# A change to a kernel

A Trainium2 kernel in raw Bass. Each change is traced through the code before it is run; then its result is given, and at the end why.

## The inputs

From the reference program:

~~~python
kernel_name = 'mk_lm_tower_d1_tok_ids512_r4_9d927a'
~~~

The reference program's inputs, by name, type and shape:

~~~text
x: int32 [2, 2048]
L0_tok_weight: float32 [64, 128]
L0_tok_end_ids: int32 [2]
L0_attn_Wq: float32 [8, 16]
L0_attn_Wk: float32 [8, 16]
L0_attn_Wv: float32 [8, 16, 16]
L0_attn_Wm: float32 [128, 128]
L0_ffn_ln_g: float32 [128]
L0_ffn_ln_b: float32 [128]
L0_ffn_w_r: float32 [8, 128]
L0_ffn_b_r: float32 [8]
L0_ffn_W1: float32 [8, 128, 512]
L0_ffn_b1: float32 [8, 512]
L0_ffn_W2: float32 [8, 512, 128]
L0_ffn_b2: float32 [8, 128]
~~~

## The kernel

This version passes the check below. Parts that the changes do not touch are left out, as marked.

~~~python
from contextlib import ExitStack
import numpy as np
import concourse.bass as bass
from concourse import mybir
F32 = mybir.dt.float32
F32R = mybir.dt.float32r
BF16 = mybir.dt.bfloat16
I32 = mybir.dt.int32
ALU = mybir.AluOpType
ACT = mybir.ActivationFunctionType
AX = mybir.AxisListType
P = 128
B, T, D = 2, 2048, 128
SYM = 64
STATES = 3
CLS = STATES * SYM
ROWS = B * CLS
NT = ROWS // P
H, HD = 8, 16
HA = HD + 1
VB = 2 * HA
LOW = 32
KR = LOW + B * H
Q_HI, Q_LO = 2 * LOW, 3 * LOW
E, DH = 8, 512
FT = DH // P
J = T // P
EPS = 1e-5
HALF = 64
PAIRS = H // 2
# ... lines 31 to 35 left out
def build(nc, x, weight, end_ids, columns, wv, wm, b_r, w1, ffn_columns, w2, out):
    ctx = ExitStack()
    with ctx:
        def sb(name, shape, dt=F32):
            return ctx.enter_context(nc.sbuf_tensor(name, shape, dt))
        def sem(name):
            return ctx.enter_context(nc.semaphore(name))
        ps = ctx.enter_context(nc.psum_tensor("ps", [P, 8, BANK], F32))
        x_i = sb("x_i", [P, B, J], I32)
        ends_i = sb("ends_i", [P, 2], I32)
        emb = sb("emb", [SYM, D])
# ... lines 47 to 50 left out
        wm_sb = sb("wm_sb", [P, D])
# ... lines 52 to 59 left out
        ident = sb("ident", [P, P])
        pick = sb("pick", [P, E], F32R)
        head_of_row = sb("head_of_row", [P, H])
        batch_of_row = sb("batch_of_row", [P, B])
# ... lines 64 to 73 stand in the diff
        warm = sb("warm", [P, 1])
        warm2 = sb("warm2", [P, 1])
        x_f = sb("x_f", [P, B, J])
        x_b = sb("x_b", [P, B * J], BF16)
        ends_f = sb("ends_f", [P, 2])
        code0 = sb("code0", [P, B, J])
        code = sb("code", [P, B, J])
        no_end = sb("no_end", [P, B, J])
        local = sb("local", [P, B, J])
# ... lines 83 to 89 stand in the diff
        carry = sb("carry", [P, B])
        count_row = sb("count_row", [B * STATES, 2, SYM])
        is_absent = sb("is_absent", [B * STATES, SYM])
        penalty = sb("penalty", [B * STATES, STATES, SYM], BF16)
        cls_row = sb("cls_row", [B * J, P], BF16)
# ... lines 95 to 97 left out
        gather = sb("gather", [SYM, 4, SYM])
        stats = sb("stats", [P, NT, 6])
        mv = sb("mv", [P, NT, 2])
        var = sb("var", [P, 2, NT])
        rstd = sb("rstd", [P, 2, NT])
        xn = sb("xn", [P, 2, D])
        xn_t = sb("xn_t", [P, 2 * P])
        xn_twice = sb("xn_twice", [P, STATES, 2, SYM])
        h0 = sb("h0", [P, NT, D])
        u_h0 = sb("u_h0", [P, NT, D])
        kq_cols = sb("kq_cols", [P, 4, LOW])
# ... lines 109 to 114 stand in the diff
        base_shift = sb("base_shift", [P, NT])
        prob = sb("prob", [P, PAIRS, STATES, ROWS])
# ... lines 117 to 119 left out
        hot_sym = (prob_flat[:, SYM * B * J // 2:SYM * B * J].bitcast(BF16)
# ... lines 121 to 124 left out
        rden = sb("rden", [P, NT, PAIRS, 2])
        heads = sb("heads", [P, NT, PAIRS, 2, HD])
        heads_t = sb("heads_t", [P, NT, P])
        h1 = sb("h1", [P, NT, D])
# ... lines 129 to 154 left out
        base = w1_flat[:, 2 * FT * ROWS:2 * FT * ROWS + ROWS].rearrange("p (t d) -> p t d", t=NT)
# ... lines 156 to 159 left out
        emb_in = sem("emb_in")
        cols_in = sem("cols_in")
        wv_in = sem("wv_in")
        small_in = sem("small_in")
# ... lines 164 to 170 left out
        select_ready = sem("select_ready")
        diag_ready = sem("diag_ready")
        key_zero = sem("key_zero")
        gather_ready = sem("gather_ready")
        h0_done = sem("h0_done")
        h0_ready = sem("h0_ready")
        var_ready = sem("var_ready")
        rstd_ready = sem("rstd_ready")
# ... lines 179 to 184 stand in the diff
        kq_zero = sem("kq_zero")
        kq_ready = sem("kq_ready")
        row_masks = sem("row_masks")
        query_zero = sem("query_zero")
        batch_rows = sem("batch_rows")
# ... lines 190 to 196 stand in the diff
        square_ready = sem("square_ready")
        near_ready = sem("near_ready")
        neart_done = sem("neart_done")
# ... lines 200 to 205 stand in the diff
        carry_done = sem("carry_done")
        hot_ready = sem("hot_ready")
        countrow_done = sem("countrow_done")
        countrow_ready = sem("countrow_ready")
        penalty_ready = sem("penalty_ready")
        keyrow_done = sem("keyrow_done")
        key_split = sem("key_split")
        count_done = sem("count_done")
        cls_ready = sem("cls_ready")
        clsrow_done = sem("clsrow_done")
        clsrow_ready = sem("clsrow_ready")
        v_ready = sem("v_ready")
        o_done = sem("o_done")
        base_coef = sem("base_coef")
        u_ready = sem("u_ready")
        headst_done = sem("headst_done")
        headst_ready = sem("headst_ready")
# ... lines 223 to 228 stand in the diff
        hn_ready = sem("hn_ready")
        hnt_done = sem("hnt_done")
# ... lines 231 to 259 left out
        dve_step = sem("dve_step")
        BK_H0, BK_XNT, BK_QV, BK_CNT, BK_CHAIN = 4, 5, 6, 7, 3
        BK_QUERY, BK_KEY = 4, 3
        DIRECT_BANKS = (0, 1)
# ... lines 264 to 269 stand in the diff
        HOT_STEPS = HT * J // HOT_RUN
        Y_GROUPS = B * J // 2
        OUTPUTS = [(0, 1), (1, 1)] + [(g, 2) for g in range(2, Y_GROUPS - 2, 2)] + [(Y_GROUPS - 2, 1), (Y_GROUPS - 1, 1)]
        SMALL = 3
        def heads_parts(i):
# ... lines 275 to 280 stand in the diff
            return ps[:, TURNED_BANKS[n % 3], 0:ROWS]
        block = ctx.enter_context(nc.Block())
        @block.sync
        def _(sp):
            sp.dma_start(x_i[:], x.rearrange("b (p j) -> p b j", p=P)).then_inc(x_in, 16)
            sp.dma_start(emb[:], weight).then_inc(emb_in, 16)
# ... lines 287 to 305 left out
        def _(pool):
            n = 0
            def step(ins):
                nonlocal n
                n += 1
                ins.then_inc(pool_step, 1)
            def settle():
                pool.wait_ge(pool_step, n)
# ... lines 314 to 326 left out
            step(G.affine_select(out=head_mask[:], in_=head_mask[:], compare_op=ALU.is_ge, fill=0.0,
                                 base=0, pattern=[[-HD, H]], channel_multiplier=1))
# ... lines 329 to 335 stand in the diff
            step(G.memset(batch_sel[:, 1], 0.0))
# ... lines 337 to 348 stand in the diff
                                     channel_multiplier=1))
                settle()
# ... lines 351 to 359 stand in the diff
            G.memset(gate[:], 0.0).then_inc(gate_zero, 1)
            pool.wait_ge(var_ready, 1)
            G.tensor_tensor(rstd[:, 1, 0:2], var[:, 1, 0:2], neg_half[:, 0:2], ALU.pow).then_inc(rstd_ready, 1)
            def low_w1(e):
                pool.wait_ge(w1_hi_ready, e + 1)
                G.tensor_tensor(w1_lo[:, e], w1_f[:, e], w1_hi[:, e].bitcast(F32), ALU.subtract).then_inc(w1_lo_ready, 1)
            def roots(i):
                for k in (1, 0):
# ... lines 368 to 377 stand in the diff
            def sum_up(e):
                pool.wait_ge(term_ready, e + 1)
# ... lines 380 to 387 left out
        def _(act):
            act.dma_start(ends_i[:], end_ids.to_broadcast([P, 2])).then_inc(end_in, 16)
            act.dma_start(cols[:], columns).then_inc(cols_in, 16)
            for dst, src in ((wm_sb[:], wm), (br_row[:], b_r.to_broadcast([P, E])), (ffn_cols[:], ffn_columns)):
                act.dma_start(dst, src).then_inc(small_in, 16)
            act.wait_ge(ident_ready, 2)
            nc.scalar.activation(warm[:], iota_part[:], ACT.Exp, scale=-1.0)
            act.wait_ge(query_zero, 1)
# ... lines 396 to 404 stand in the diff
            def squares(n):
                k, st = n // STATES, n % STATES
                act.wait_ge(turned_done, n + 1)
                nc.scalar.activation(prob[:, k, st], turned_bank(n), ACT.Square, scale=0.5).then_inc(square_ready, 1)
            def spread_near(i):
                act.wait_ge(closest_ready, PAIRS * (i + 1))
                nc.scalar.activation(near[:, i], closest[:, i].unsqueeze(2).to_broadcast([P, H, SYM]), ACT.Square,
                                     scale=0.5).then_inc(near_ready, 1)
            def exps(i, k):
                act.wait_ge(shift_ready, i * PAIRS + k + 1)
                p = prob[:, k, :, tile(i)]
# ... lines 416 to 440 stand in the diff
                squares(n)
            spread_near(1)
            for n in range(9, 12):
                squares(n)
# ... lines 445 to 463 stand in the diff
            nc.scalar.activation(warm2[:], iota_part[:], ACT.Gelu)
            act.wait_ge(small_in, 16 * SMALL)
# ... lines 466 to 491 left out
        def _(dve):
            n = 0
            def step(ins):
                nonlocal n
                n += 1
                ins.then_inc(dve_step, 1)
            def settle():
                dve.wait_ge(dve_step, n)
# ... lines 500 to 507 left out
            V.tensor_reduce(batch_of_row[:], ident[:].rearrange("p (j b h) -> p b j h", b=B, h=H), AX.XY,
                            ALU.add).then_inc(row_masks, 1)
            settle()
            for s, k in ((1, 1), (2, 0)):
# ... lines 512 to 522 stand in the diff
                                        op0=ALU.is_equal, op1=ALU.max))
            settle()
            step(V.tensor_scalar(no_end[:], code[:], 0.0, None, ALU.is_equal))
            settle()
# ... lines 527 to 538 stand in the diff
            settle()
            step(V.tensor_scalar(total_none[:], total_row[:], 0.0, None, ALU.is_equal))
            settle()
            V.tensor_tensor_scan(carry_row[:, 0:P][:, ::-1], total_none[:, ::-1], total_row[:, ::-1], 0.0,
                                 ALU.mult, ALU.add).then_inc(carry_ready, 1)
            def moments(src, i, st, m):
                step(V.bn_stats(st[:, i], src))
# ... lines 546 to 579 stand in the diff
                                ALU.mult).then_inc(xn_ready, 1)
# ... lines 581 to 583 left out
            V.tensor_scalar(kq_cols[:, 0:2, 0:B * H].rearrange("p g (b h) -> p g b h", b=B),
                            head_mask[:].unsqueeze(1).unsqueeze(1).to_broadcast([P, 2, B, H]), wk_col, None,
                            ALU.mult).then_inc(kq_ready, 1)
            V.tensor_scalar(kq_cols[:, 2:4, 0:H], head_mask[:].unsqueeze(1).to_broadcast([P, 2, H]), wq_col, None,
                            ALU.mult).then_inc(kq_ready, 1)
            dve.wait_ge(wv_in, 16)
            V.tensor_tensor(wv_diag[:].rearrange("p (h e) -> p h e", h=H), wv_rows[:].unsqueeze(1).to_broadcast([P, H, HD]),
# ... lines 591 to 614 stand in the diff
            V.tensor_copy(keys_hl[0:KR], key_rows[0:KR]).then_inc(key_split, 1)
# ... lines 616 to 621 stand in the diff
                                head_of_row[:, 2 * k:2 * k + 2].unsqueeze(1).unsqueeze(3).to_broadcast(pair),
                                ALU.mult).then_inc(side_ready, 1)
            def closest_keys(i, k):
                n = i * PAIRS + k
                dve.wait_ge(direct_done, n + 1)
                V.tensor_reduce(closest[:, i, 2 * k:2 * k + 2],
                                direct_bank(n).rearrange("p (s m c) -> p m s c", s=STATES, m=2), AX.XY, ALU.min,
                                apply_absolute_value=True).then_inc(closest_ready, 1)
            def shift(i, k):
                dve.wait_ge(square_ready, STATES * (k + 1))
                dve.wait_ge(neart_done, i + 1)
# ... lines 633 to 667 stand in the diff
                     .rearrange("p k (b m e) -> p b k m e", b=B, m=2))
                rows = ((0, P, i // 2),) if i != 1 else ((0, HALF, 0), (HALF, P, 1))
                for a, z, b in rows:
                    step(V.reciprocal(rden[a:z, i], o[a:z, b, :, :, HD]))
                settle()
                for a, z, b in rows:
                    V.tensor_tensor(heads[a:z, i], o[a:z, b, :, :, 0:HD], rden[a:z, i].unsqueeze(3)
# ... lines 675 to 683 stand in the diff
            def double_norm(i):
                dve.wait_ge(rstd3_ready, 2 * i + 1)
                V.tensor_scalar(hn[:, i], h1[:, i], mv3[:, i, 0:1], rstd3[:, i, 1:2], ALU.subtract, ALU.mult).then_inc(hn_ready, 1)
            def split_rows(i):
                c = slice(i * P, (i + 1) * P)
                dve.wait_ge(hnt_ready, i + 1)
                V.tensor_copy(hn_hi[:, c], hn_t[:, c]).then_inc(hn_split, 1)
                dve.wait_ge(hn_split, 2 * i + 1)
                V.tensor_tensor(hn_lo[:, c], hn_t[:, c], hn_hi[:, c].bitcast(F32), ALU.subtract).then_inc(hn_split, 1)
            def read_logits(i):
                dve.wait_ge(logit_done, i + 1)
                V.tensor_tensor(logit[:, i], ps[:, ROUTE_BANKS[i], P:P + E], br_row[:], ALU.add).then_inc(logit_read, 1)
            def base_rows(i):
                dve.wait_ge(rstd3_ready, 2 * i + 2)
                step(V.tensor_scalar(w_ln[:, i], h1[:, i], mv3[:, i, 0:1], rstd3[:, i, 0:1], ALU.subtract, ALU.mult))
# ... lines 699 to 752 stand in the diff
            V.tensor_tensor(shifted[:], logit[:], top[:].to_broadcast([P, NT, E]), ALU.subtract).then_inc(shifted_ready, 1)
            pairs = [P, NT, E, E]
            other = logit[:].unsqueeze(2).to_broadcast(pairs)
# ... lines 756 to 811 left out
            for n, (a, z) in enumerate(((0, 2), (2, 3))):
# ... lines 813 to 815 left out
                V.tensor_tensor(tab[:, a:z, 1], ps[:, a:z, 0:D], tab[:, a:z, 0].bitcast(F32), ALU.subtract).then_inc(table_ready, 1)
            for g in range(Y_GROUPS):
                dve.wait_ge(y_hi, g + 1)
                dst = y[:, g * 2 // J, g * 2 % J:g * 2 % J + 2]
                V.tensor_tensor(dst, ps[:, (g + NT) % 8, :].rearrange("p (j k d) -> p j k d", j=2, k=2)[:, :, 1], dst,
                                ALU.add).then_inc(y_ready, 1)
# ... lines 822 to 866 stand in the diff
                for st in range(STATES):
# ... lines 868 to 877 stand in the diff
                if n >= 2:
                    pe.wait_ge(closest_ready, n - 1)
                M(direct_bank(n), query_side[:, tile(i)],
                  key_side[:, :, 2 * k:2 * k + 2].rearrange("p s m c -> p s (m c)"), start=True,
# ... lines 882 to 890 stand in the diff
                  start=True, stop=True).then_inc(turned_done, 1)
            def turn_near(i):
                pe.wait_ge(near_ready, i + 1)
                if i == 0:
                    pe.wait_ge(key_split, 2)
# ... lines 896 to 901 left out
            def weighted(i, k):
                pe.wait_ge(prob_ready, i * PAIRS + k + 1)
                if i == 0 and k == 0:
                    pe.wait_ge(clsrow_ready, 1)
                    pe.wait_ge(v_ready, B + B * STATES)
                if k == 0 and i >= 2:
                    pe.wait_ge(heads_ready, heads_parts(i - 2))
                for st in range(STATES):
                    mm = M(ps[:, O_BANKS[i % 2], k * P:(k + 1) * P], prob[:, k, st, tile(i)], v_cnt[:, st, k],
                           start=(st == 0), stop=(st == STATES - 1))
                mm.then_inc(o_done, 1)
            def turn_back(i):
# ... lines 914 to 928 stand in the diff
                    pe.wait_ge(logit_read, 1)
                nc.tensor.transpose(ps[:, ROUTE_BANKS[i], 0:P], hn[:, i], ident[:]).then_inc(hnt_done, 1)
            def route(i):
                pe.wait_ge(hnt_ready, i + 1)
                M(ps[:, ROUTE_BANKS[i], P:P + E], hn_t[:, i * P:(i + 1) * P], wr_t, start=True, stop=True).then_inc(logit_done, 1)
# ... lines 934 to 946 left out
            weighted(1, 1)
            turn_back(0)
            weighted(1, 2)
# ... lines 950 to 966 stand in the diff
                if k >= 4:
# ... lines 968 to 1076 left out
~~~

## The check

Each version is built for the chip and then run in the instruction-level simulator with its race detector on. The run must end, and the outputs must be finite and agree with the reference within bounds. A version can fail by a data race, a semaphore race, a deadlock, NaN or inf, wrong values, a read of memory that it has not written, or a refusal by the build. The simulator fills memory that was never written with NaN and refuses most reads of bytes that still belong to an earlier tile.

## Change 1, to the kernel above

~~~diff
--- before.py
+++ after.py
@@ -64,10 +64,11 @@
         half_of_row = sb("half_of_row", [P, 2])
         iota_part = sb("iota_part", [P, 1])
         iota_row = sb("iota_row", [P, SYM], BF16)
-        iota_code = sb("iota_code", [P, B * STATES])
+        iota_code = sb("iota_code", [P, STATES])
         hot_id = sb("hot_id", [P, HT])
         head_mask = sb("head_mask", [P, H])
         batch_sel = sb("batch_sel", [B * STATES, 8, B, H], BF16)
+        own_batch = sb("own_batch", [B * STATES, B])
         state_absent = sb("state_absent", [B * STATES, STATES])
         before = sb("before", [P, E, E])
         neg_half = sb("neg_half", [P, NT])
@@ -83,7 +84,7 @@
         final = sb("final", [P, B, J])
         state = sb("state", [P, B, J])
         cls = sb("cls", [P, B, J])
-        hot_code = sb("hot_code", [P, B * J, B * STATES], BF16)
+        hot_code = sb("hot_code", [P, J, B, STATES], BF16)
         total_row = sb("total_row", [B, P])
         total_none = sb("total_none", [B, P])
         carry_row = sb("carry_row", [B, P + 1])
@@ -109,6 +110,8 @@
         keys_hl = sb("keys_hl", [P, STATES, SYM], F32R)
         key_side = sb("key_side", [P, STATES, H, SYM], F32R)
         query_side = sb("query_side", [P, ROWS], F32R)
+        count = sb("count", [P, B * STATES])
+        v_rows = sb("v_rows", [P, STATES * D])
         count_half = sb("count_half", [P, B * STATES, 2])
         v_cnt = sb("v_cnt", [P, STATES, PAIRS, P])
         base_scale = sb("base_scale", [P, NT])
@@ -179,6 +182,7 @@
         var3_ready = sem("var3_ready")
         rstd3_ready = sem("rstd3_ready")
         xn_ready = sem("xn_ready")
+        xf_ready = sem("xf_ready")
         xnt_done = sem("xnt_done")
         xnt_ready = sem("xnt_ready")
         twice_ready = sem("twice_ready")
@@ -190,7 +194,10 @@
         queryrow_done = sem("queryrow_done")
         query_split = sem("query_split")
         value_zero = sem("value_zero")
+        xb_ready = sem("xb_ready")
+        moments_done = sem("moments_done")
         side_ready = sem("side_ready")
+        last_side = sem("last_side")
         direct_done = sem("direct_done")
         closest_ready = sem("closest_ready")
         turned_done = sem("turned_done")
@@ -200,6 +207,7 @@
         shift_ready = sem("shift_ready")
         prob_ready = sem("prob_ready")
         v_done = sem("v_done")
+        values_copied = sem("values_copied")
         total_ready = sem("total_ready")
         total_done = sem("total_done")
         carry_ready = sem("carry_ready")
@@ -223,6 +231,7 @@
         heads_ready = sem("heads_ready")
         att_done = sem("att_done")
         att_read = sem("att_read")
+        h1_ready = sem("h1_ready")
         base_ready = sem("base_ready")
         baset_done = sem("baset_done")
         baset_ready = sem("baset_ready")
@@ -264,6 +273,7 @@
         TURNED_BANKS = (2, 4, 5)
         NEAR_BANKS = (3, 2, 1)
         O_BANKS = (7, 6)
+        CHAIN_BANKS = (3, 0, 3)
         ROUTE_BANKS = (4, 5, 4)
         TILE_COLS = (slice(0, P), slice(P, 2 * P), slice(HALF, HALF + P))
         HOT_RUN = J // 2
@@ -275,6 +285,8 @@
             return (1, 3, 4)[i]
         def tile(i):
             return slice(i * P, (i + 1) * P)
+        def att_bank(i):
+            return CHAIN_BANKS[i]
         def direct_bank(n):
             return ps[:, DIRECT_BANKS[n % 2], 0:CLS * 2]
         def turned_bank(n):
@@ -329,7 +341,7 @@
             settle()
             G.affine_select(out=head_mask[:], in_=head_mask[:], compare_op=ALU.is_ge, fill=0.0,
                             base=HD - 1, pattern=[[HD, H]], channel_multiplier=-1).then_inc(mask_ready, 1)
-            G.iota(iota_code[:], pattern=[[1, B * STATES]], base=0, channel_multiplier=0,
+            G.iota(iota_code[:], pattern=[[1, STATES]], base=0, channel_multiplier=0,
                    allow_small_or_imprecise_dtypes=True).then_inc(iota_ready, 1)
             step(G.memset(neg_half[:], -0.5))
             step(G.memset(batch_sel[:, 0], 1.0))
@@ -337,12 +349,17 @@
             step(G.memset(batch_sel[:, 2], 1.0))
             step(G.memset(batch_sel[:, 3:8], 0.0))
             step(G.memset(state_absent[:], 0.0))
+            step(G.memset(own_batch[:], 1.0))
             step(G.memset(before[:], 1.0))
             settle()
             step(G.affine_select(out=batch_sel[:, 0:3, 0], in_=batch_sel[:, 0:3, 0], compare_op=ALU.is_ge, fill=0.0,
                                  base=STATES - 1, pattern=[[0, 3], [0, H]], channel_multiplier=-1))
             step(G.affine_select(out=batch_sel[:, 0:3, 1], in_=batch_sel[:, 0:3, 1], compare_op=ALU.is_ge, fill=0.0,
                                  base=-STATES, pattern=[[0, 3], [0, H]], channel_multiplier=1))
+            step(G.affine_select(out=own_batch[:, 0:1], in_=own_batch[:, 0:1], compare_op=ALU.is_ge, fill=0.0,
+                                 base=STATES - 1, pattern=[[0, 1]], channel_multiplier=-1))
+            step(G.affine_select(out=own_batch[:, 1:2], in_=own_batch[:, 1:2], compare_op=ALU.is_ge, fill=0.0,
+                                 base=-STATES, pattern=[[0, 1]], channel_multiplier=1))
             for b in range(B):
                 step(G.affine_select(out=state_absent[:], in_=state_absent[:], compare_op=ALU.not_equal,
                                      fill=ABSENT, base=-STATES * b, pattern=[[-1, STATES]],
@@ -351,9 +368,7 @@
             G.affine_select(out=before[:], in_=before[:], compare_op=ALU.is_gt, fill=0.0, base=0,
                             pattern=[[1, E], [-1, E]], channel_multiplier=0).then_inc(select_ready, 1)
             step(G.memset(keys_hl[:].bitcast(F32), 0.0))
-            G.memset(v_cnt[:], 0.0).then_inc(value_zero, 1)
-            settle()
-            pool.wait_ge(value_zero, 1)
+            settle()
             G.memset(keys_hl[Q_HI:Q_HI + H].bitcast(F32), -1.0).then_inc(key_zero, 1)
             G.memset(keys_hl[Q_LO:Q_LO + H].bitcast(F32), -1.0).then_inc(key_zero, 1)
             pool.wait_ge(key_zero, 2)
@@ -368,10 +383,33 @@
                     pool.wait_ge(var3_ready, 2 * i + 2 - k)
                     G.tensor_tensor(rstd3[:, i, k:k + 1], var3[:, i, k:k + 1], neg_half[:, 0:1],
                                     ALU.pow).then_inc(rstd3_ready, 1)
-            low_w1(0)
             pool.wait_ge(var_ready, 2)
             G.tensor_tensor(rstd[:, 0], var[:, 0], neg_half[:], ALU.pow).then_inc(rstd_ready, 1)
-            for e in range(1, E):
+            def weigh_counts():
+                pool.wait_ge(values_copied, 2)
+                pool.wait_ge(row_masks, 2)
+                step(G.tensor_tensor(count_half[:], count[:].unsqueeze(2)
+                                     .to_broadcast([P, B * STATES, 2]), half_of_row[:].unsqueeze(1)
+                                     .to_broadcast([P, B * STATES, 2]), ALU.mult))
+                settle()
+                pool.wait_ge(value_zero, 1)
+                for b in range(B):
+                    G.tensor_copy(v_cnt[:, :, :, b * VB:(b + 1) * VB].rearrange("p s k (m e) -> p s k m e", m=2)[..., HD],
+                                  count_half[:, b * STATES:(b + 1) * STATES].unsqueeze(2)
+                                  .to_broadcast([P, STATES, PAIRS, 2])).then_inc(v_ready, 1)
+            def weigh_values(b):
+                heads_of = [P, PAIRS, 2, HD]
+                for st in range(STATES):
+                    G.tensor_tensor(v_cnt[:, st, :, b * VB:(b + 1) * VB].rearrange("p k (m e) -> p k m e", m=2)[..., 0:HD],
+                                    v_rows[:, st * D:(st + 1) * D].rearrange("p (k m e) -> p k m e", k=PAIRS, m=2),
+                                    count_half[:, b * STATES + st].unsqueeze(1).unsqueeze(3).to_broadcast(heads_of),
+                                    ALU.mult).then_inc(v_ready, 1)
+            weigh_counts()
+            weigh_values(0)
+            weigh_values(1)
+            pool.wait_ge(side_ready, PAIRS - 1)
+            pool.wait_ge(last_side, 2)
+            for e in range(E):
                 low_w1(e)
             for i in range(NT):
                 roots(i)
@@ -396,9 +434,15 @@
             act.wait_ge(row_masks, 1)
             nc.scalar.activation(query_side[0:KR].rearrange("p (b q) -> p b q", b=B),
                                  batch_of_row[0:KR].unsqueeze(2).to_broadcast([KR, B, CLS]), ACT.Copy).then_inc(batch_rows, 1)
-            act.wait_ge(h0_done, 1)
-            nc.scalar.activation(h0[:], ps[:, BK_H0, 0:NT * D].rearrange("p (t d) -> p t d", t=NT),
-                                 ACT.Copy).then_inc(h0_ready, 1)
+            act.wait_ge(xf_ready, 1)
+            nc.scalar.activation(x_b[:], x_f[:].rearrange("p b j -> p (b j)"), ACT.Copy).then_inc(xb_ready, 1)
+            nc.scalar.activation(v_cnt[:, :, :, B * VB:P].rearrange("p s k n -> p (s k) n"),
+                                 ident[:, 0:P - B * VB].unsqueeze(1).to_broadcast([P, STATES * PAIRS, P - B * VB]),
+                                 ACT.Copy, scale=0.0).then_inc(value_zero, 1)
+            for n, (a, z) in enumerate(((0, 2), (2, 3))):
+                act.wait_ge(h0_done, n + 1)
+                nc.scalar.activation(h0[:, a:z], ps[:, BK_H0, a * D:z * D].rearrange("p (t d) -> p t d", d=D),
+                                     ACT.Copy).then_inc(h0_ready, 1)
             def high_w1(e):
                 act.wait_ge(w1_in[e // 2], 16)
                 nc.scalar.activation(w1_hi[:, e], w1_f[:, e], ACT.Copy).then_inc(w1_hi_ready, 1)
@@ -416,25 +460,43 @@
                 nc.scalar.activation(p, p, ACT.Exp, scale=-1.0).then_inc(prob_ready, 1)
             def turn_heads(i):
                 act.wait_ge(headst_done, i + 1)
-                nc.scalar.activation(heads_t[:, i], ps[:, BK_CHAIN, 2 * P:3 * P], ACT.Copy).then_inc(headst_ready, 1)
+                nc.scalar.activation(heads_t[:, i], ps[:, att_bank(i), 2 * P:3 * P], ACT.Copy).then_inc(headst_ready, 1)
+            def take_residual(i):
+                act.wait_ge(att_done, i + 1)
+                nc.scalar.activation(h1[:, i], ps[:, att_bank(i), 3 * P:4 * P], ACT.Copy).then_inc(h1_ready, 1)
             def take_rows(i):
                 act.wait_ge(hnt_done, i + 1)
                 nc.scalar.activation(hn_t[:, tile(i)], ps[:, ROUTE_BANKS[i], 0:P], ACT.Identity, scale=g_col,
                                      bias=b_col).then_inc(hnt_ready, 1)
             for e in range(E):
                 high_w1(e)
-            act.wait_ge(clsrow_done, 1)
-            nc.scalar.activation(cls_row[:], ps[0:B * J, BK_CNT, 384:512], ACT.Copy).then_inc(clsrow_ready, 1)
-            act.wait_ge(queryrow_done, 1)
-            nc.scalar.activation(query_side[Q_HI:Q_LO + H], ps[Q_HI:Q_LO + H, BK_QUERY, 0:ROWS],
-                                 ACT.Copy).then_inc(query_split, 1)
             def residual_base(i):
                 if i == 0:
                     act.wait_ge(base_coef, 1)
                 nc.scalar.activation(u_h0[:, i], h0[:, i], ACT.Identity, scale=base_scale[:, i:i + 1],
                                      bias=base_shift[:, i:i + 1]).then_inc(u_ready, 1)
+            for i in range(NT):
+                residual_base(i)
+            act.wait_ge(clsrow_done, 1)
+            nc.scalar.activation(cls_row[:], ps[0:B * J, BK_CNT, 384:512], ACT.Copy).then_inc(clsrow_ready, 1)
+            act.wait_ge(keyrow_done, 1)
+            nc.scalar.activation(query_side[Q_HI:Q_LO + H].rearrange("p (b q) -> p b q", b=B),
+                                 ps[Q_HI:Q_LO + H, BK_KEY, 0:CLS].unsqueeze(1).to_broadcast([Q_LO + H - Q_HI, B, CLS]),
+                                 ACT.Copy).then_inc(query_split, 1)
+            def spread_keys(h):
+                act.wait_ge(key_split, 2)
+                nc.scalar.activation(key_side[:, :, h], keys_hl[:].bitcast(F32), ACT.Copy,
+                                     scale=head_of_row[:, h:h + 1]).then_inc(last_side, 1)
+            spread_keys(H - 2)
+            spread_keys(H - 1)
             act.wait_ge(cols_in, 16)
-            for n in range(5):
+            squares(0)
+            squares(1)
+            act.wait_ge(count_done, 1)
+            nc.scalar.activation(count[:], ps[:, BK_CNT, 256:256 + B * STATES], ACT.Copy).then_inc(values_copied, 1)
+            act.wait_ge(v_done, 1)
+            nc.scalar.activation(v_rows[:], ps[:, BK_QV, 0:STATES * D], ACT.Copy).then_inc(values_copied, 1)
+            for n in range(2, 5):
                 squares(n)
             spread_near(0)
             for n in range(5, 9):
@@ -445,19 +507,20 @@
                 exps(0, n - 9)
             exps(0, 3)
             spread_near(2)
-            for i in range(NT):
-                residual_base(i)
             for k in range(PAIRS):
                 exps(1, k)
-            turn_heads(0)
             exps(2, 0)
             exps(2, 1)
+            turn_heads(0)
+            exps(2, 2)
+            exps(2, 3)
+            take_residual(0)
             turn_heads(1)
-            exps(2, 2)
             take_rows(0)
-            exps(2, 3)
+            take_residual(1)
+            turn_heads(2)
             take_rows(1)
-            turn_heads(2)
+            take_residual(2)
             take_rows(2)
             act.wait_ge(shifted_ready, 1)
             nc.scalar.activation(e_exp[:], shifted[:], ACT.Exp).then_inc(gexp_ready, 1)
@@ -512,11 +575,12 @@
                 step(V.tensor_scalar(end_hot[:, s:s + 1], iota_part[0:SYM], ends_f[0:SYM, k:k + 1], 1.5,
                                      ALU.is_equal, ALU.mult))
             dve.wait_ge(x_in, 16)
-            step(V.tensor_copy(x_f[:], x_i[:]))
+            V.tensor_copy(x_f[:], x_i[:]).then_inc(xf_ready, 1)
             settle()
             blocks = [SYM, 4, SYM]
             V.tensor_tensor(gather[:], ident[0:SYM, 0:SYM].unsqueeze(1).to_broadcast(blocks),
                             end_hot[:].unsqueeze(2).to_broadcast(blocks), ALU.add).then_inc(gather_ready, 1)
+            dve.wait_ge(xf_ready, 1)
             step(V.tensor_scalar(code0[:], x_f[:], ends_f[:, 0:1], 2.0, ALU.is_equal, ALU.mult))
             settle()
             step(V.scalar_tensor_tensor(out=code[:], in0=x_f[:], scalar=ends_f[:, 1:2], in1=code0[:],
@@ -527,12 +591,11 @@
             for b in range(B):
                 V.tensor_tensor_scan(local[:, b, ::-1], no_end[:, b, ::-1], code[:, b, ::-1], 0.0,
                                      ALU.mult, ALU.add).then_inc(total_ready, 1)
-            step(V.tensor_copy(x_b[:], x_f[:].rearrange("p b j -> p (b j)")))
             def hot_symbols(b):
                 half = slice(b * J, (b + 1) * J)
                 V.tensor_tensor(hot_sym[:, :, half], x_b[:, half].unsqueeze(1).to_broadcast([P, SYM, J]),
                                 iota_sym[:, :, half], ALU.is_equal).then_inc(hot_ready, 1)
-            settle()
+            dve.wait_ge(xb_ready, 1)
             hot_symbols(0)
             dve.wait_ge(total_done, 1)
             step(V.tensor_copy(total_row[:], ps[0:B, BK_CNT, 0:P]))
@@ -546,34 +609,27 @@
                 settle()
                 step(V.bn_aggr(m[:, i], st[:, i]))
                 settle()
+            dve.wait_ge(h0_ready, 1)
+            for i in range(2):
+                V.bn_stats(stats[:, i], h0[:, i]).then_inc(moments_done, 1)
             dve.wait_ge(carry_done, 1)
-            step(V.tensor_copy(carry[:], ps[:, BK_CNT, P:P + B]))
+            step(V.tensor_copy(carry[:], ps[:, BK_XNT, 2 * P:2 * P + B]))
             settle()
             for b in range(B):
                 step(V.tensor_tensor_scan(final[:, b, ::-1], no_end[:, b, ::-1], code[:, b, ::-1],
                                           carry[:, b:b + 1], ALU.mult, ALU.add))
             settle()
             step(V.tensor_tensor(state[:], final[:], no_end[:], ALU.mult))
-            settle()
-            step(V.tensor_scalar(final[:, 1], state[:, 1], float(STATES), None, ALU.add))
-            step(V.tensor_copy(final[:, 0], state[:, 0]))
-            settle()
+            dve.wait_ge(moments_done, 2)
+            for i in range(2):
+                step(V.bn_aggr(mv[:, i], stats[:, i]))
+            settle()
+            V.tensor_scalar(var[:, 1, 0:2], mv[:, 0:2, 1], 1.0 + EPS, EPS * EPS, ALU.mult, ALU.add).then_inc(var_ready, 1)
             dve.wait_ge(iota_ready, 2)
-            codes = [P, B * J, B * STATES]
-            V.tensor_tensor(hot_code[:], final[:].rearrange("p b j -> p (b j)").unsqueeze(2).to_broadcast(codes),
-                            iota_code[:].unsqueeze(1).to_broadcast(codes), ALU.is_equal).then_inc(hot_ready, 1)
-            dve.wait_ge(h0_ready, 1)
-            for i in range(NT):
-                step(V.bn_stats(stats[:, i], h0[:, i]))
-            settle()
-            for i in range(NT):
-                step(V.bn_aggr(mv[:, i], stats[:, i]))
-            settle()
-            V.tensor_scalar(var[:, 1, 0:2], mv[:, 0:2, 1], 1.0 + EPS, EPS * EPS, ALU.mult, ALU.add).then_inc(var_ready, 1)
-            V.tensor_scalar(var[:, 0], mv[:, :, 1], EPS, None, ALU.add).then_inc(var_ready, 1)
+            codes = [P, J, B, STATES]
+            V.tensor_tensor(hot_code[:], state[:].rearrange("p b j -> p j b").unsqueeze(3).to_broadcast(codes),
+                            iota_code[:].unsqueeze(1).unsqueeze(1).to_broadcast(codes), ALU.is_equal).then_inc(hot_ready, 1)
             hot_symbols(1)
-            V.scalar_tensor_tensor(out=cls[:], in0=state[:], scalar=float(SYM), in1=x_f[:], op0=ALU.mult,
-                                   op1=ALU.add).then_inc(cls_ready, 1)
             dve.wait_ge(rstd_ready, 1)
             for i in range(2):
                 V.tensor_scalar(xn[:, i], h0[:, i], mv[:, i, 0:1], rstd[:, 1, i:i + 1], ALU.subtract,
@@ -591,24 +647,39 @@
                             head_mask[:].unsqueeze(2).to_broadcast([P, H, HD]), ALU.mult).then_inc(diag_ready, 1)
             dve.wait_ge(xnt_done, 1)
             V.tensor_copy(xn_t[:], ps[:, BK_XNT, 0:2 * P]).then_inc(xnt_ready, 1)
+            V.scalar_tensor_tensor(out=cls[:], in0=state[:], scalar=float(SYM), in1=x_f[:], op0=ALU.mult,
+                                   op1=ALU.add).then_inc(cls_ready, 1)
+            dve.wait_ge(h0_ready, 2)
+            step(V.bn_stats(stats[:, 2], h0[:, 2]))
+            settle()
+            step(V.bn_aggr(mv[:, 2], stats[:, 2]))
+            settle()
+            V.tensor_scalar(var[:, 0], mv[:, :, 1], EPS, None, ALU.add).then_inc(var_ready, 1)
+            dve.wait_ge(select_ready, 1)
+            dve.wait_ge(countrow_done, 1)
+            counts = [B * STATES, 2, SYM]
+            V.tensor_scalar(count_row[:], ps[0:B * STATES, BK_CNT, 128:128 + SYM].unsqueeze(1).to_broadcast(counts),
+                            own_batch[:, 0:1], None, ALU.mult).then_inc(countrow_ready, 1)
+            dve.wait_ge(countrow_ready, 1)
+            V.scalar_tensor_tensor(out=count_row[:], in0=ps[0:B * STATES, BK_CNT, 128 + SYM:128 + 2 * SYM].unsqueeze(1)
+                                   .to_broadcast(counts), scalar=own_batch[:, 1:2], in1=count_row[:], op0=ALU.mult,
+                                   op1=ALU.add).then_inc(countrow_ready, 1)
+            dve.wait_ge(countrow_ready, 2)
+            step(V.tensor_scalar(is_absent[:], count_row[:, 0], 0.0, None, ALU.is_equal))
+            settle()
+            pens = [B * STATES, STATES, SYM]
+            V.tensor_tensor(penalty[:], is_absent[:].unsqueeze(1).to_broadcast(pens),
+                            state_absent[:].unsqueeze(2).to_broadcast(pens), ALU.mult).then_inc(penalty_ready, 1)
             V.tensor_copy(xn_twice[:], ps[:, BK_XNT, 0:CLS].rearrange("p (s c) -> p s c", s=STATES).unsqueeze(2)
                           .to_broadcast([P, STATES, 2, SYM])).then_inc(twice_ready, 1)
             step(V.tensor_reduce(head_of_row[:], ident[:].rearrange("p (j h) -> p h j", h=H), AX.X, ALU.add))
-            step(V.tensor_reduce(half_of_row[:], ident[:].rearrange("p (m c) -> p m c", m=2), AX.X, ALU.add))
-            dve.wait_ge(queryrow_done, 1)
-            dve.wait_ge(query_split, 1)
-            V.tensor_tensor(query_side[Q_LO:Q_LO + H], ps[Q_LO:Q_LO + H, BK_QUERY, 0:ROWS],
-                            query_side[Q_LO:Q_LO + H].bitcast(F32), ALU.subtract).then_inc(query_split, 1)
-            dve.wait_ge(select_ready, 1)
-            dve.wait_ge(countrow_done, 1)
-            V.tensor_copy(count_row[:], ps[0:B * STATES, BK_CNT, 192:192 + SYM].unsqueeze(1)
-                          .to_broadcast([B * STATES, 2, SYM])).then_inc(countrow_ready, 1)
-            dve.wait_ge(countrow_ready, 1)
-            step(V.tensor_scalar(is_absent[:], count_row[:, 0], 0.0, None, ALU.is_equal))
-            settle()
-            pens = [B * STATES, STATES, SYM]
-            V.tensor_tensor(penalty[:], is_absent[:].unsqueeze(1).to_broadcast(pens),
-                            state_absent[:].unsqueeze(2).to_broadcast(pens), ALU.mult).then_inc(penalty_ready, 1)
+            V.tensor_reduce(half_of_row[:], ident[:].rearrange("p (m c) -> p m c", m=2), AX.X, ALU.add).then_inc(row_masks, 1)
+            def residual_coefficients():
+                dve.wait_ge(rstd_ready, 2)
+                step(V.tensor_scalar(base_scale[:], rstd[:, 0], 1.0, None, ALU.add))
+                V.scalar_tensor_tensor(out=base_shift[:], in0=mv[:, :, 0], scalar=-1.0, in1=rstd[:, 0], op0=ALU.mult,
+                                       op1=ALU.mult).then_inc(base_coef, 1)
+            residual_coefficients()
             dve.wait_ge(keyrow_done, 1)
             dve.wait_ge(key_zero, 2)
             key_rows = ps[:, BK_KEY, 0:CLS].rearrange("p (s c) -> p s c", s=STATES)
@@ -616,6 +687,13 @@
             dve.wait_ge(key_split, 1)
             V.tensor_tensor(keys_hl[LOW:KR], key_rows[LOW:KR], keys_hl[LOW:KR].bitcast(F32), ALU.subtract).then_inc(key_split, 1)
             dve.wait_ge(key_split, 2)
+            settle()
+            def query_low():
+                dve.wait_ge(query_split, 1)
+                V.tensor_tensor(query_side[Q_LO:Q_LO + H].rearrange("p (b q) -> p b q", b=B),
+                                ps[Q_LO:Q_LO + H, BK_KEY, 0:CLS].unsqueeze(1).to_broadcast([H, B, CLS]),
+                                query_side[Q_LO:Q_LO + H].bitcast(F32).rearrange("p (b q) -> p b q", b=B),
+                                ALU.subtract).then_inc(query_split, 1)
             def spread_keys(k):
                 pair = [P, STATES, 2, SYM]
                 V.tensor_tensor(key_side[:, :, 2 * k:2 * k + 2], keys_hl[:].bitcast(F32).unsqueeze(2).to_broadcast(pair),
@@ -633,35 +711,11 @@
                 p = prob[:, k, :, tile(i)]
                 V.tensor_tensor(p, p, ps[:, NEAR_BANKS[i], k * P:(k + 1) * P].unsqueeze(1).to_broadcast([P, STATES, P]),
                                 ALU.subtract).then_inc(shift_ready, 1)
-            def weigh_counts():
-                dve.wait_ge(count_done, 1)
-                step(V.tensor_tensor(count_half[:], ps[:, BK_CNT, 256:256 + B * STATES].unsqueeze(2)
-                                     .to_broadcast([P, B * STATES, 2]), half_of_row[:].unsqueeze(1)
-                                     .to_broadcast([P, B * STATES, 2]), ALU.mult))
-                settle()
-                dve.wait_ge(value_zero, 1)
-                for b in range(B):
-                    V.tensor_copy(v_cnt[:, :, :, b * VB:(b + 1) * VB].rearrange("p s k (m e) -> p s k m e", m=2)[..., HD],
-                                  count_half[:, b * STATES:(b + 1) * STATES].unsqueeze(2)
-                                  .to_broadcast([P, STATES, PAIRS, 2])).then_inc(v_ready, 1)
-            def weigh_values(b):
-                dve.wait_ge(v_done, 1)
-                heads_of = [P, PAIRS, 2, HD]
-                for st in range(STATES):
-                    V.tensor_tensor(v_cnt[:, st, :, b * VB:(b + 1) * VB].rearrange("p k (m e) -> p k m e", m=2)[..., 0:HD],
-                                    ps[:, BK_QV, st * D:(st + 1) * D].rearrange("p (k m e) -> p k m e", k=PAIRS, m=2),
-                                    count_half[:, b * STATES + st].unsqueeze(1).unsqueeze(3).to_broadcast(heads_of),
-                                    ALU.mult).then_inc(v_ready, 1)
             def class_ids():
                 for t, a, z, own, first in ((0, 0, P, 1, 0), (1, 0, HALF, 1, P), (1, HALF, P, 0, -1), (2, 0, HALF, 0, -1),
                                             (2, HALF, P, 1, -HALF), (3, 0, P, 1, HALF)):
                     step(V.tensor_scalar(hot_id[a:z, t:t + 1], iota_part[a:z], float(own), float(first), ALU.mult,
                                          ALU.add))
-            def residual_coefficients():
-                dve.wait_ge(rstd_ready, 2)
-                step(V.tensor_scalar(base_scale[:], rstd[:, 0], 1.0, None, ALU.add))
-                V.scalar_tensor_tensor(out=base_shift[:], in0=mv[:, :, 0], scalar=-1.0, in1=rstd[:, 0], op0=ALU.mult,
-                                       op1=ALU.mult).then_inc(base_coef, 1)
             def normalise_heads(i):
                 dve.wait_ge(o_done, PAIRS * (i + 1))
                 o = (ps[:, O_BANKS[i % 2]].rearrange("p (k n) -> p k n", k=PAIRS)[:, :, 0:B * VB]
@@ -675,9 +729,7 @@
                                     .to_broadcast([z - a, PAIRS, 2, HD]), ALU.mult).then_inc(heads_ready, 1)
             def residual(i):
                 dve.wait_ge(att_done, i + 1)
-                dve.wait_ge(u_ready, i + 1)
-                V.tensor_tensor(h1[:, i], ps[:, BK_CHAIN, 3 * P:4 * P], u_h0[:, i], ALU.add).then_inc(att_read, 1)
-                dve.wait_ge(att_read, i + 1)
+                dve.wait_ge(h1_ready, i + 1)
                 moments(h1[:, i], i, stats3, mv3)
                 V.tensor_scalar(var3[:, i, 1:2], mv3[:, i, 1:2], 1.0 + EPS, EPS * EPS, ALU.mult, ALU.add).then_inc(var3_ready, 1)
                 V.tensor_scalar(var3[:, i, 0:1], mv3[:, i, 1:2], EPS, None, ALU.add).then_inc(var3_ready, 1)
@@ -699,54 +751,37 @@
                 settle()
                 V.tensor_tensor(base[:, i], h1[:, i], w_ln[:, i], ALU.add).then_inc(base_ready, 1)
             spread_keys(0)
+            query_low()
             spread_keys(1)
-            dve.wait_ge(query_split, 2)
             closest_keys(0, 0)
             spread_keys(2)
-            closest_keys(0, 1)
-            spread_keys(3)
-            closest_keys(0, 2)
-            closest_keys(0, 3)
-            weigh_counts()
-            weigh_values(0)
-            closest_keys(1, 0)
-            closest_keys(1, 1)
-            weigh_values(1)
-            closest_keys(1, 2)
-            closest_keys(1, 3)
-            shift(0, 0)
-            closest_keys(2, 0)
-            shift(0, 1)
-            closest_keys(2, 1)
-            shift(0, 2)
-            closest_keys(2, 2)
-            shift(0, 3)
-            closest_keys(2, 3)
-            residual_coefficients()
+            for n in range(1, 8):
+                closest_keys(n // PAIRS, n % PAIRS)
+            for k in range(PAIRS):
+                shift(0, k)
+                closest_keys(2, k)
             for k in range(PAIRS):
                 shift(1, k)
             normalise_heads(0)
-            shift(2, 0)
-            shift(2, 1)
+            for k in range(PAIRS):
+                shift(2, k)
+            dve.wait_ge(small_in, 16 * SMALL)
             residual(0)
-            shift(2, 2)
-            shift(2, 3)
+            normalise_heads(1)
             double_norm(0)
-            normalise_heads(1)
-            dve.wait_ge(small_in, 16 * SMALL)
+            normalise_heads(2)
             residual(1)
             split_rows(0)
             double_norm(1)
-            normalise_heads(2)
+            residual(2)
             read_logits(0)
+            split_rows(1)
+            double_norm(2)
+            read_logits(1)
             base_rows(0)
-            split_rows(1)
-            residual(2)
-            read_logits(1)
-            double_norm(2)
-            base_rows(1)
             split_rows(2)
             read_logits(2)
+            base_rows(1)
             dve.wait_ge(logit_read, NT)
             step(V.tensor_reduce(top[:, :, 0], logit[:], AX.X, ALU.max))
             settle()
@@ -822,45 +857,44 @@
         @block.tensor
         def _(pe):
             M = nc.tensor.matmul
+            pe.wait_ge(emb_in, 16)
+            pe.wait_ge(gather_ready, 1)
+            gathered = gather[:].rearrange("k s c -> k (s c)")
+            def embed(i):
+                return M(ps[:, BK_H0, i * D:(i + 1) * D], gathered[:, TILE_COLS[i]], emb[:], start=True, stop=True)
+            embed(0)
+            embed(1).then_inc(h0_done, 1)
             pe.wait_ge(total_ready, B)
             pe.wait_ge(ident_ready, 2)
             nc.tensor.transpose(ps[0:B, BK_CNT, 0:P], local[:, :, 0], ident[:]).then_inc(total_done, 1)
-            pe.wait_ge(emb_in, 16)
-            pe.wait_ge(gather_ready, 1)
-            gathered = gather[:].rearrange("k s c -> k (s c)")
-            for i in range(NT):
-                if i == NT - 1:
-                    pe.wait_ge(carry_ready, 1)
-                    nc.tensor.transpose(ps[:, BK_CNT, P:P + B], carry_row[:, 1:P + 1],
-                                        ident[0:B, 0:B]).then_inc(carry_done, 1)
-                mm = M(ps[:, BK_H0, i * D:(i + 1) * D], gathered[:, TILE_COLS[i]], emb[:], start=True, stop=True)
-            mm.then_inc(h0_done, 1)
-            for b in range(B):
-                pe.wait_ge(hot_ready, 2 + b)
-                for k in range(b * J, (b + 1) * J):
-                    mm = M(ps[0:B * STATES, BK_CNT, 192:192 + SYM], hot_code[:, k], hot_sym[:, :, k],
-                           start=(k == 0), stop=(k == B * J - 1))
+            pe.wait_ge(h0_ready, 1)
+            embed(2).then_inc(h0_done, 1)
+            pe.wait_ge(carry_ready, 1)
+            nc.tensor.transpose(ps[:, BK_XNT, 2 * P:2 * P + B], carry_row[:, 1:P + 1],
+                                ident[0:B, 0:B]).then_inc(carry_done, 1)
+            pe.wait_ge(hot_ready, 3)
+            for j in range(J):
+                if j == J // 2:
+                    for i in range(2):
+                        pe.wait_ge(xn_ready, i + 1)
+                        xt = nc.tensor.transpose(ps[:, BK_XNT, i * P:(i + 1) * P], xn[:, i], ident[:])
+                    xt.then_inc(xnt_done, 1)
+                mm = M(ps[0:B * STATES, BK_CNT, 128:128 + B * SYM], hot_code[:, j].rearrange("p b s -> p (b s)"),
+                       hot_sym[:].rearrange("p c (b j) -> p j b c", b=B)[:, j], start=(j == 0), stop=(j == J - 1))
             mm.then_inc(countrow_done, 1)
-            for i in range(2):
-                pe.wait_ge(xn_ready, i + 1)
-                xt = nc.tensor.transpose(ps[:, BK_XNT, i * P:(i + 1) * P], xn[:, i], ident[:])
-            xt.then_inc(xnt_done, 1)
-            pe.wait_ge(cls_ready, 1)
-            nc.tensor.transpose(ps[0:B * J, BK_CNT, 384:512], cls[:].rearrange("p b j -> p (b j)"),
-                                ident[:]).then_inc(clsrow_done, 1)
             pe.wait_ge(xnt_ready, 1)
             pe.wait_ge(kq_ready, 2)
             kq = kq_cols[:].rearrange("p g n -> p (g n)")
             M(ps[:, BK_KEY, 0:CLS], kq, xn_t[:, 0:CLS], start=True, stop=False)
-            pe.wait_ge(h0_ready, 1)
-            M(ps[:, BK_QUERY, 0:2 * P], kq, xn_t[:], start=True, stop=True)
-            M(ps[:, BK_QUERY, 2 * P:ROWS], kq, xn_t[:, HALF:HALF + P], start=True, stop=True).then_inc(queryrow_done, 1)
             pe.wait_ge(penalty_ready, 1)
             M(ps[:, BK_KEY, 0:CLS], batch_sel[:].rearrange("k g b h -> k (g b h)"),
               penalty[:].rearrange("k s c -> k (s c)"), start=False, stop=True).then_inc(keyrow_done, 1)
-            pe.wait_ge(countrow_ready, 1)
+            pe.wait_ge(countrow_ready, 2)
             M(ps[:, BK_CNT, 256:256 + B * STATES], count_row[:].rearrange("k m c -> k (m c)"),
               ident[0:B * STATES, 0:B * STATES], start=True, stop=True).then_inc(count_done, 1)
+            pe.wait_ge(cls_ready, 1)
+            nc.tensor.transpose(ps[0:B * J, BK_CNT, 384:512], cls[:].rearrange("p b j -> p (b j)"),
+                                ident[:]).then_inc(clsrow_done, 1)
             def values():
                 pe.wait_ge(diag_ready, 1)
                 pe.wait_ge(twice_ready, 1)
@@ -868,10 +902,15 @@
                     mm = M(ps[:, BK_QV, st * D:(st + 1) * D], xn_twice[:, st].rearrange("p m c -> p (m c)"), wv_diag[:],
                            start=True, stop=True)
                 mm.then_inc(v_done, 1)
+            def wait_side(k):
+                if k < PAIRS - 1:
+                    pe.wait_ge(side_ready, k + 1)
+                else:
+                    pe.wait_ge(last_side, 2)
             def direct(n):
                 i, k = n // PAIRS, n % PAIRS
                 if i == 0:
-                    pe.wait_ge(side_ready, k + 1)
+                    wait_side(k)
                 if n == 0:
                     pe.wait_ge(query_split, 2)
                     pe.wait_ge(batch_rows, 1)
@@ -882,9 +921,11 @@
                   stop=True).then_inc(direct_done, 1)
             def turned(n):
                 k, st = n // STATES, n % STATES
-                pe.wait_ge(side_ready, k + 1)
+                wait_side(k)
                 if n >= 3:
                     pe.wait_ge(square_ready, n - 2)
+                elif n == 1:
+                    pe.wait_ge(h0_ready, 2)
                 elif n == 2:
                     pe.wait_ge(twice_ready, 1)
                 M(turned_bank(n), key_side[:, st, 2 * k:2 * k + 2].rearrange("p m c -> p (m c)"), query_side[:],
@@ -914,15 +955,15 @@
                 pe.wait_ge(heads_ready, heads_parts(i))
                 if i == 0:
                     pe.wait_ge(shift_ready, PAIRS)
-                if i >= 1:
-                    pe.wait_ge(att_read, i)
-                nc.tensor.transpose(ps[:, BK_CHAIN, 2 * P:3 * P], heads[:, i].rearrange("p k m d -> p (k m d)"),
+                nc.tensor.transpose(ps[:, att_bank(i), 2 * P:3 * P], heads[:, i].rearrange("p k m d -> p (k m d)"),
                                     ident[:]).then_inc(headst_done, 1)
             def output(i):
                 pe.wait_ge(headst_ready, i + 1)
                 if i == 0:
                     pe.wait_ge(small_in, 16 * SMALL)
-                M(ps[:, BK_CHAIN, 3 * P:4 * P], heads_t[:, i], wm_sb[:], start=True, stop=True).then_inc(att_done, 1)
+                pe.wait_ge(u_ready, i + 1)
+                M(ps[:, att_bank(i), 3 * P:4 * P], heads_t[:, i], wm_sb[:], start=True, stop=False)
+                M(ps[:, att_bank(i), 3 * P:4 * P], ident[:], u_h0[:, i], start=False, stop=True).then_inc(att_done, 1)
             def turn_rows(i):
                 pe.wait_ge(hn_ready, i + 1)
                 if i == 2:
@@ -950,17 +991,17 @@
             output(0)
             weighted(1, 3)
             weighted(2, 0)
+            weighted(2, 1)
+            weighted(2, 2)
             turn_back(1)
-            weighted(2, 1)
+            weighted(2, 3)
+            output(1)
             turn_rows(0)
-            weighted(2, 2)
-            output(1)
+            turn_back(2)
             route(0)
-            weighted(2, 3)
+            output(2)
             turn_rows(1)
-            turn_back(2)
             route(1)
-            output(2)
             def up(e, f, rows=slice(0, ROWS)):
                 k = e * FT + f
                 pe.wait_ge(w1_lo_ready, e + 1)
~~~

### Trace

1. Hunks in order.
   - Tensors: `iota_code` becomes 3 wide, `own_batch` [6,2] is new, `hot_code` becomes [P,J,B,STATES], `count` and `v_rows` are new. New semaphores: `xf_ready`, `xb_ready`, `moments_done`, `last_side`, `values_copied`, `h1_ready`.
   - `CHAIN_BANKS = (3, 0, 3)` and `att_bank`.
   - Pool: own_batch masks; v_cnt memset removed; count and value weighting moved here from DVE; `low_w1` placed after it.
   - ACT: x_b copy, zero columns of v_cnt, h0 in two parts, early `residual_base`, queries from BK_KEY, two key heads, count and v_rows copies, `take_residual`.
   - DVE: reordered front end, two-step `count_row`, `query_low`, new tail order.
   - PE: `embed`, one count matmul per j, carry in bank 5, no query matmuls, residual added in PSUM, new tail order.

2. own_batch. Memset 1.0, `settle()`, then two selects. Column 0 keeps 2-p >= 0 (rows 0..2) and column 1 keeps p-3 >= 0 (rows 3..5). The state_absent loop settles before `before` increments `select_ready`, and DVE waits on `select_ready` before its first read. Closed.

3. Counts. For each j, lhsT is [P, 6] (b,s) and rhs is [P, 2, 64] (b',c), giving 6x128 at bank 7 columns 128:256. Does the cross-batch part leak? Row (b,s) takes columns 0:64 times own_batch 0, plus columns 64:128 times own_batch 1, so only its own batch is kept. The in-place second pass waits `countrow_ready` 1; is_absent and PE wait for 2. The transposes at j=8 go to bank 5, so the open group's bits in bank 7 stay. hot_ready reaches 3 through hot_symbols(0), hot_code and hot_symbols(1). `state` is complete by the `settle()` after bn_aggr. Closed.

4. Front-end banks.
   - Bank 4: ACT reads h0 tiles 0,1 after h0_done 1; embed(2) waits h0_ready 1; turned(1) waits h0_ready 2.
   - Bank 5: the carry sits at 256:258. PE then writes 0:256 after xn_ready, which DVE raises after copying the carry.
   - Bank 7: the count matmul waits countrow_ready 2, when DVE has finished reading. The class transpose follows, and ACT waits clsrow_done before reading the bank. weighted(0,0) waits clsrow_ready and v_ready 8, and v_ready needs values_copied 2, so both ACT reads of banks 7 and 6 are over.

5. Queries from BK_KEY. Is the penalty added to them? batch_sel groups 3:8 are zero, so partitions 64..127 receive 0. The old query columns were 0:256 then 64:192. With the fourth block equal to state 0, that is the 192 key columns twice, which the broadcast [40,2,192] gives. The fourth gather block's contents depend on left-out lines 500 to 507; the row layout (b, state, symbol) requires it.
   Does ACT collide with DVE in bank 3? Both start after keyrow_done. ACT reads partitions 64:104, while DVE reads 0:48 and 32:48. The Trainium skill's PSUM page says different quadrants of one bank may be accessed together; these are quadrants 2,3 against 0,1. `query_low` reads 96:104 only after query_split 1, when ACT is done. No collision by that rule.

6. Key side. DVE spreads k=0,1,2; ACT spreads heads 6 and 7, which are pair 3. PE's `wait_side(3)` waits last_side 2. ACT waits key_split 2, behind key_zero 2 and head_of_row on DVE, so keys_hl is complete. The scale is [P,1], and ScalarE accepts pointer scales per the Trainium skill's ScalarE page. The values are rounded keys times 0 or 1.

7. v_cnt. Who writes every byte without the memset? ACT writes columns 68:128 as 0 times ident (finite, ident_ready waited). Pool writes HD for each (b,s,k,m) and 0:HD for each: 2*2*17 = 68 columns. Coverage is full. v_ready totals 2 + 6 = 8, as waited. Pool waits values_copied 2, row_masks 2 and value_zero 1, and count_half is settled. Pool touches SBUF only. Closed.

8. Can ACT block before values_copied 2? It needs turned(0), turned(1), count_done and v_done. turned(5) waits square_ready 3, which now comes after v_done, so `values()` must be issued before turned(5). Its call is in left-out lines. The old DVE order read v before closest_keys(1,0), so values() already stood before direct(6). The printed lines show no cycle; this stays a small open point.

9. ACT's early waits. residual_base(0) waits base_coef, which needs rstd_ready 2, var_ready 2, h0_ready 2 and countrow_done. None needs a later ACT instruction. Pool raises rstd_ready 2 before `weigh_counts`, so no cycle.

10. turn_heads(0) now follows exps(2,1), which needs shift(2,1) and neart_done 3. PE's output(0) waits for turn_heads(0). Is turn_near(2) issued earlier? Between output(0) and weighted(2,0) stands only weighted(1,3), and nothing is hidden between turn_back(0) and output(0). Since weighted(2,0) also needs near tile 2, turn_near(2) lies before. Closed.

11. Tail, by hand.
    - att_done 1, take_residual(0), h1_ready 1, residual(0), normalise_heads(1) giving heads_ready 3, turn_back(1), weighted(2,3).
    - turn_heads(1), then output(1). double_norm(0) gives turn_rows(0). normalise_heads(2) gives heads_ready 4 and turn_back(2).
    - take_rows(0) gives route(0); take_residual(1); turn_heads(2) gives output(2).
    - residual(1), split_rows(0), double_norm(1), turn_rows(1), take_rows(1), route(1); take_residual(2), residual(2).
    Each wait is met by an instruction that does not depend on it.

12. Chain banks. turn_back(0) waits shift_ready 4, so near tile 0 in bank 3 has been read. turn_back(1) writes bank 0, whose last reader is closest(2,2); that precedes normalise_heads(1) on DVE. turn_back(2) rewrites bank 3 after turn_rows(0) waited hn_ready 1, which follows h1_ready 1, so the ACT read is over. The two output matmuls are adjacent: start=True, then start=False on the same columns. u_ready i+1 guards u_h0.

13. att_read has lost its only printed increment, and its printed waits are gone. PE and up-projection lines past 968 are left out; a hidden wait on it would hang, and none is printed. base_rows(1) now follows split_rows(2). That matters only if hidden PE code turns base 1 before turn_rows(2), which is not shown. queryrow_done has no printed waiter left.

14. Space grows by about 1.4 KB per partition; the total cannot be formed.

15. The riskiest new access is the rewrite of bank 3 by turn_back(2), closed by `pe.wait_ge(hn_ready, i + 1)` in turn_rows(0). Next is the bank-3 split of ACT and DVE by quadrant. Remaining doubt lies in unseen PE order and unseen att_read waits. No fault follows from the printed lines, so the forecast is a pass.

Verdict before the run: it passes the check (chance of passing: 76 in 100).

### Result

The version failed with a data race.

~~~text
RaceCondition: Single-core race (core 0)
READ(rden) without proper synchronization with prior op WRITE(rden) which is DVE instruction #75, but this READ is only synchronized with DVE instructions through #69.
Prior Instruction I-621 : DVE Reciprocal wait:S[o_done]>=4 out=[dt.float32@rden_set:[[24, 128], [1, 8]]] in=[dt.float32@ps_set+3600:[[4096, 128], [128, 4], [17, 2]]]  update:S[dve_step]++1
Current Instruction I-623 : DVE TensorTensor wait:S[dve_step]>=8 out=[dt.float32@heads_set:[[384, 128], [1, 128]]] in=[dt.float32@ps_set+3584:[[4096, 128], [128, 4], [17, 2], [1, 16]], dt.float32@rden_set:[[24, 128], [1, 8], [0, 16]]] op=AluOpType.mult  update:S[heads_ready]++1
~~~

## Trying a fix

The message says that I-623, the multiply in `normalise_heads(0)`, reads `rden` while I-621, DVE instruction #75, may still be writing it; the read is covered only through #69. I-621 increments `dve_step`, yet I-623 waits for just 8, although far more than 8 steps stand before it. The DVE function keeps its step count in `n`, which `step` raises and `settle` waits for. The change added `for n in range(1, 8):` in that same function body, so the loop leaves the count at 7. The reciprocal's `step` makes it 8, long since reached, and the wait orders nothing. The later settles in `moments`, `base_rows` and after `top` suffer too. The simplest repair leaves the count alone. Renaming the loop variable cures every one; an extra wait would cure one. The `n` inside `closest_keys` is local, and no printed Pool loop uses `n`.

~~~diff
--- before.py
+++ after.py
@@ -756,6 +756,6 @@
             closest_keys(0, 0)
             spread_keys(2)
-            for n in range(1, 8):
-                closest_keys(n // PAIRS, n % PAIRS)
+            for turn in range(1, 8):
+                closest_keys(turn // PAIRS, turn % PAIRS)
             for k in range(PAIRS):
                 shift(0, k)
~~~

With the count kept, `settle()` in `normalise_heads(0)` waits for the total that includes the reciprocal's own increment, so the multiply follows the write of `rden`; the later settles are right again. The calls of `closest_keys` and their order stay the same, and no space or semaphore is added. The waits now really hold, but each counts only earlier DVE steps, so no cycle arises. The remaining risk is a second fault in the rebuilt tail or in left-out lines, such as a wait on `att_read`. Chance of passing: 82 in 100.

The patched version passed the check.

The pass bears out the cause: the rename alone, with nothing else altered, ends the race. It does not settle how the patched version fares on a chip, where it was not run. The patch cures the fault and gives up no overlap and no part of the change. The DVE function also holds `for n, (a, z) in enumerate(((0, 2), (2, 3))):`, which rebinds the counter late; no printed `settle()` of that function follows it, but a rename there would be safer.

## Why change 1 failed

The rule is Python's scoping: a `for` loop in a function body rebinds a name of that body, and helpers that declare the name `nonlocal` then see the new value. The rule comes from the printed code. That this same-engine read needs a wait comes from the message. Before the change the `closest_keys` calls stood unrolled, so no printed line between them and the reciprocal set the counter back.

A chip is likely harmed too (not run). The Trainium skill's VectorE page says the DRAIN does not make a same-engine read-after-write safe, and measured stale reads between consecutive DVE operations without a semaphore. The `rden` read in `normalise_heads(0)`, the `stats3` read in `moments` and the first `mv3` read after it in `residual` have that form: each directly follows its writer on DVE.

The trace in hindsight. No step visited the loop variable. Step 1 listed "new tail order" for DVE without recording `for n in range(1, 8):`, and step 11 took `residual`, `normalise_heads(1)` and `normalise_heads(2)` as correct inside, checking only cross-engine semaphores; no step looked inside `normalise_heads(0)`. It assumed that every `settle()` still waited for the true count. The printed `n = 0`, `nonlocal n` and `dve.wait_ge(dve_step, n)` at the top of the DVE function show otherwise.

Step 11's order of waits holds, but its chain through `residual(0)` rested on `moments`, whose settles were empty as well. Step 15's "No fault follows from the printed lines" is false. The trace named no second fault, and the patched version showed none. Its open points, the hidden place of `values()` in step 8 and hidden `att_read` waits in step 13, are not what the message reports, and neither stopped the patched version.

To carry over. When a change adds a loop to an engine function whose wait helper counts steps in a `nonlocal` variable, check that the loop variable is not that counter, and compute the value of the next wait by hand.
